# A change to a kernel

A Trainium2 kernel in Tile for eight cores. Each change is traced through the code before it is run; then its result is given, and at the end why.

## The inputs

From the reference program:

~~~python
kernel_name = 'mk_prb_d1_jaxref_r4_e6328b'
~~~

The reference program's inputs, by name, type and shape, before any split over the cores:

~~~text
L0_attn_x: bfloat16 [2, 2048, 256]
L0_attn_W_in: bfloat16 [256, 1024]
L0_attn_conv_w: bfloat16 [4, 1, 512]
L0_attn_conv_b: bfloat16 [512]
L0_attn_W_x: bfloat16 [512, 96]
L0_attn_W_dt: bfloat16 [64, 512]
L0_attn_b_dt: bfloat16 [512]
L0_attn_A_log: bfloat16 [512, 16]
L0_attn_D: bfloat16 [512]
L0_attn_W_out: bfloat16 [512, 256]
L0_ffn_gate_w: bfloat16 [15, 256]
L0_ffn_fc1_w: bfloat16 [15, 512, 256]
L0_ffn_fc1_b: bfloat16 [15, 512]
L0_ffn_geglu_mult: bfloat16 [15, 256]
L0_ffn_fc2_w: bfloat16 [15, 256, 256]
L0_ffn_fc2_b: bfloat16 [15, 256]
L0_ffn_s_fc1_w: bfloat16 [1024, 256]
L0_ffn_s_fc1_b: bfloat16 [1024]
L0_ffn_s_geglu_mult: bfloat16 [512]
L0_ffn_s_fc2_w: bfloat16 [256, 512]
L0_ffn_s_fc2_b: bfloat16 [256]
~~~

## The kernel

This version passes the check below.

~~~python
from contextlib import ExitStack
import numpy as np
import concourse.bass as bass
from concourse import mybir
BF = mybir.dt.bfloat16
F32 = mybir.dt.float32
ACT = mybir.ActivationFunctionType
ALU = mybir.AluOpType
ENG = mybir.EngineType
GROUPS = [list(range(8))]
ALL8 = ("core_a", "core_b", "hbm")
E = 15
NS = 16
def input_shard_spec():
    return {
        "L0_attn_A_log": (("core_b", "hbm"), None),
        "L0_ffn_fc1_w": (None, ("core_b", "hbm"), None),
        "L0_ffn_fc2_w": (None, ("core_b", "hbm"), None),
        "L0_ffn_s_fc1_w": (ALL8, None),
        "L0_ffn_s_fc2_w": (ALL8, None),
    }
def kernel(tc, ins, outs):
    nc = tc.nc
    with ExitStack() as ctx:
        ctx.enter_context(tc.manual_schedule(engines={ENG.PE, ENG.Activation, ENG.DVE, ENG.Pool, ENG.SP}))
        body(tc, nc, ins, outs, ctx)
def body(tc, nc, ins, outs, ctx):
    x = ins["L0_attn_x"]
    out = outs[0]
    const = ctx.enter_context(tc.sbuf_pool(name="const", bufs=1))
    dram = ctx.enter_context(tc.tile_pool(name="dram", bufs=1, space=bass.MemoryType.DRAM))
    accp = ctx.enter_context(tc.psum_pool(name="accp", bufs=1))
    psp = ctx.enter_context(tc.psum_pool(name="psp", bufs=4))
    yps = ctx.enter_context(tc.psum_pool(name="yps", bufs=2))
    ffp = ctx.enter_context(tc.sbuf_pool(name="ffp", bufs=3))
    cbp = ctx.enter_context(tc.sbuf_pool(name="cbp", bufs=4))
    fctx = ExitStack()
    front = fctx.enter_context(tc.sbuf_pool(name="front", bufs=1))
    def ps(shape, dt, name):
        return psp.tile(shape, dt, name=name, tag="ps")
    def ps2(shape, dt, name):
        return yps.tile(shape, dt, name=name, tag="py")
    win = front.tile([128, 2, 512], BF, name="win")
    win2 = const.tile([128, 2, 512], BF, name="win2")
    s1r = front.tile([128, 256], BF, name="s1r")
    s2r = front.tile([32, 512], BF, name="s2r")
    gw = front.tile([15, 256], BF, name="gw")
    wx = front.tile([128, 4, 96], BF, name="wx")
    nc.sync.dma_start(out=s1r[:], in_=ins["L0_ffn_s_fc1_w"][:, :])
    nc.scalar.dma_start(out=gw[:], in_=ins["L0_ffn_gate_w"][:, :])
    ident = const.tile([128, 128], BF, name="ident")
    nc.gpsimd.memset(ident[:], 0.0)
    nc.gpsimd.affine_select(out=ident[:], in_=ident[:], compare_op=ALU.not_equal, fill=1.0,
                            base=0, pattern=[[-1, 128]], channel_multiplier=1)
    v1 = front.tile([56, 128], BF, name="v1")
    nc.gpsimd.dma_start(out=v1[0:16, :], in_=ins["L0_attn_conv_w"].rearrange("k o (m p) -> (k o m) p", p=128))
    nc.gpsimd.dma_start(out=v1[16:20, :], in_=ins["L0_attn_conv_b"].rearrange("(m p) -> m p", p=128))
    pid = nc.partition_id()
    q = pid % 4
    b = pid // 4
    xt = const.tile([128, 4, 256], BF, name="xt")
    xv = x.rearrange("b (c q p) d -> q b c p d", c=4, q=4)
    nc.sync.dma_start(out=xt[:], in_=xv[bass.ds(q, 1), bass.ds(b, 1)].rearrange("q b c p d -> p (q b c) d"))
    xh = front.tile([12, 256], BF, name="xh")
    xrows = x.rearrange("b t d -> (b t) d")
    r0 = b * 2048 + q * 128
    for c in range(4):
        rr = bass.ds((r0 + 4093) % 4096, 3) if c == 0 else bass.ds(r0 + (c * 512 - 3), 3)
        (nc.scalar if c < 2 else nc.gpsimd).dma_start(out=xh[3 * c:3 * c + 3, :], in_=xrows[rr, :])
    tab = np.ones((8, 12, 1), np.float32)
    tab[0, 0:3] = 0.0
    tab[4, 0:3] = 0.0
    masks = nc.inline_tensor(tab, name="halo_masks")
    hm = front.tile([12, 1], F32, name="hm")
    nc.scalar.dma_start(out=hm[:], in_=masks[bass.ds(pid, 1)].rearrange("a p o -> (a p) o"))
    nc.gpsimd.dma_start(out=v1[40:56, :], in_=ins["L0_ffn_geglu_mult"][bass.ds(b * 7, 8)].rearrange("e (m p) -> (e m) p", p=128))
    nc.gpsimd.dma_start(out=v1[20:24, :], in_=ins["L0_attn_b_dt"].rearrange("(m p) -> m p", p=128))
    nc.gpsimd.dma_start(out=v1[24:28, :], in_=ins["L0_attn_D"].rearrange("(m p) -> m p", p=128))
    nc.gpsimd.dma_start(out=v1[28:36, :], in_=ins["L0_ffn_s_fc1_b"].rearrange("(m p) -> m p", p=128))
    nc.gpsimd.dma_start(out=v1[36:40, :], in_=ins["L0_ffn_s_geglu_mult"].rearrange("(m p) -> m p", p=128))
    fc1r = front.tile([128, 8, 256], BF, name="fc1r")
    fc2r = front.tile([128, 4, 256], BF, name="fc2r")
    f1 = ins["L0_ffn_fc1_w"]
    f2 = ins["L0_ffn_fc2_w"]
    def load_half(hf):
        nc.sync.dma_start(out=fc1r[:, 4 * hf:4 * hf + 4, :], in_=f1[bass.ds(b * 7 + 4 * hf, 4)].rearrange("e r d -> r e d"))
        nc.sync.dma_start(out=fc2r[:, 2 * hf:2 * hf + 2, :],
                          in_=f2[bass.ds(b * 7 + 4 * hf, 4)].rearrange("e d f -> (e d) f").rearrange("(i p) f -> p i f", p=128))
    winv = ins["L0_attn_W_in"].rearrange("(k p) n -> p k n", p=128)
    nc.sync.dma_start(out=win[:], in_=winv[:, :, 0:512])
    nc.sync.dma_start(out=s2r[:], in_=ins["L0_ffn_s_fc2_w"][:, :])
    load_half(0)
    nc.sync.dma_start(out=wx[:], in_=ins["L0_attn_W_x"].rearrange("(m p) n -> p m n", p=128))
    wdt = front.tile([64, 512], BF, name="wdt")
    nc.sync.dma_start(out=wdt[:], in_=ins["L0_attn_W_dt"][:, :])
    alog = front.tile([128, NS], BF, name="alog")
    nc.sync.dma_start(out=alog[:], in_=ins["L0_attn_A_log"][:, :])
    v2 = front.tile([60, 128], BF, name="v2")
    nc.sync.dma_start(out=v2[:], in_=ins["L0_ffn_fc1_b"].rearrange("e (m p) -> (e m) p", p=128))
    wout = const.tile([128, 4, 256], BF, name="wout")
    nc.sync.dma_start(out=wout[:], in_=ins["L0_attn_W_out"].rearrange("(m p) n -> p m n", p=128))
    load_half(1)
    nc.sync.dma_start(out=win2[:], in_=winv[:, :, 512:1024])
    b2 = front.tile([16, 256], BF, name="b2")
    nc.sync.dma_start(out=b2[0:15, :], in_=ins["L0_ffn_fc2_b"][:, :])
    nc.sync.dma_start(out=b2[15:16, :], in_=ins["L0_ffn_s_fc2_b"].rearrange("(o n) -> o n", o=1))
    st = front.tile([128, 5, 6], F32, name="st")
    mv = front.tile([128, 5, 2], F32, name="mv")
    rstd = front.tile([128, 4], F32, name="rstd")
    rsth = front.tile([12, 1], F32, name="rsth")
    xn = front.tile([128, 4, 256], BF, name="xn")
    xnh = front.tile([12, 256], BF, name="xnh")
    comb = front.tile([128, 4, 16], BF, name="comb")
    nc.vector.memset(comb[:, :, 15:16], 1.0)
    for c in range(4):
        nc.vector.bn_stats(out=st[:, c, :], in_=xt[:, c, :])
    for c in range(4):
        nc.vector.bn_aggr(out=mv[:, c, :], in_=st[:, c, :])
    nc.vector.tensor_scalar(out=rstd[:], in0=mv[:, 0:4, 1], scalar1=1e-5, scalar2=None, op0=ALU.add)
    nc.scalar.activation(out=rstd[:], in_=rstd[:], func=ACT.Sqrt)
    nc.vector.bn_stats(out=st[0:12, 4, :], in_=xh[:])
    nc.vector.reciprocal(out=rstd[:], in_=rstd[:])
    for c in range(4):
        nc.vector.tensor_scalar(out=xn[:, c, :], in0=xt[:, c, :], scalar1=mv[:, c, 0:1], scalar2=rstd[:, c:c + 1],
                                op0=ALU.subtract, op1=ALU.mult)
        if c == 0:
            nc.vector.bn_aggr(out=mv[0:12, 4, :], in_=st[0:12, 4, :])
        elif c == 1:
            nc.vector.tensor_scalar(out=rsth[:], in0=mv[0:12, 4, 1:2], scalar1=1e-5, scalar2=None, op0=ALU.add)
            nc.scalar.activation(out=rsth[:], in_=rsth[:], func=ACT.Sqrt)
    nc.vector.reciprocal(out=rsth[:], in_=rsth[:])
    nc.vector.tensor_tensor(out=rsth[:], in0=rsth[:], in1=hm[:], op=ALU.mult)
    nc.vector.tensor_scalar(out=xnh[:], in0=xh[:], scalar1=mv[0:12, 4, 0:1], scalar2=rsth[:],
                            op0=ALU.subtract, op1=ALU.mult)
    stage = [const.tile([128, 1152 if i == 0 else 768], BF, name="stage%d" % i) for i in range(4)]
    wag = [const.tile([128, 8, 1152 if i == 0 else 768], BF, name="wag%d" % i) for i in range(4)]
    vt = const.tile([128, 56], F32, name="vt")
    mult = vt[:, 40:56].rearrange("p (e k) -> p k e", k=2)
    pss = ps([128, 384], BF, "pss")
    for k in range(2):
        nc.tensor.transpose(pss[:, k * 128:(k + 1) * 128], s1r[:, k * 128:(k + 1) * 128], ident[:])
    pg = ps2([128, 2, 16], BF, "pg")
    for k in range(2):
        nc.tensor.transpose(pg[:, k, 0:15], gw[:, k * 128:(k + 1) * 128], ident[0:15, 0:15])
    gT = front.tile([128, 2, 15], BF, name="gT")
    nc.scalar.copy(out=gT[:], in_=pg[:, :, 0:15])
    def piece_transposes(i):
        pp = ps([128, 768], BF, "pp")
        for k in range(2):
            for e in range(2):
                o = (k * 2 + e) * 128
                nc.tensor.transpose(pp[:, o:o + 128], fc1r[:, 2 * i + e, k * 128:(k + 1) * 128], ident[:])
        for k in range(2):
            nc.tensor.transpose(pp[:, 512 + k * 128:640 + k * 128], fc2r[:, i, k * 128:(k + 1) * 128], ident[:])
        return pp
    def piece_store(i, pp):
        off = 384 if i == 0 else 0
        nc.scalar.copy(out=stage[i][:, off:off + 512], in_=pp[:, 0:512])
        nc.vector.tensor_tensor(out=stage[i][:, off + 512:off + 768].rearrange("p (k e f) -> p k e f", k=2, e=2),
                                in0=pp[:, 512:768].rearrange("p (k e f) -> p k e f", k=2, e=2),
                                in1=mult[:, :, 2 * i:2 * i + 2].unsqueeze(3).to_broadcast([128, 2, 2, 64]), op=ALU.mult)
    xnT = const.tile([128, 2, 4, 131], BF, name="xnT")
    pt = ps([128, 2, 4, 128], BF, "pt")
    for c in range(4):
        for k in range(2):
            nc.tensor.transpose(pt[:, k, c, :], xn[:, c, k * 128:(k + 1) * 128], ident[:])
    ph = ps2([128, 2, 4, 3], BF, "ph")
    for k in range(2):
        nc.tensor.transpose(ph[:, k, :, :].rearrange("p c t -> p (c t)"), xnh[:, k * 128:(k + 1) * 128], ident[0:12, 0:12])
    pv1 = ps2([128, 56], BF, "pv1")
    nc.tensor.transpose(pv1[:], v1[:], ident[0:56, 0:56])
    nc.scalar.copy(out=xnT[:, 1, :, 3:131], in_=pt[:, 1])
    nc.vector.tensor_copy(out=xnT[:, 0, :, 3:131], in_=pt[:, 0])
    nc.vector.tensor_copy(out=xnT[:, :, :, 0:3], in_=ph[:])
    nc.vector.tensor_copy(out=vt[:], in_=pv1[:])
    diag = front.tile([128, 16, 128], BF, name="diag")
    xs = front.tile([128, 4, 4, 131], BF, name="xs")
    u = const.tile([128, 4, 512], BF, name="u")
    sres = const.tile([128, 4, 512], BF, name="sres")
    ex = front.tile([128, 4, 2, 4, 2, 128], BF, name="ex")
    for m in range(4):
        for k in range(4):
            i = k * 4 + m
            (nc.vector if m == 0 else nc.gpsimd).tensor_scalar(out=diag[:, i, :], in0=ident[:], scalar1=vt[:, i:i + 1],
                                                              scalar2=None, op0=ALU.mult)
    plg = ps2([128, 4, 16], F32, "plg")
    for m in range(4):
        for hh in range(2):
            pi = ps([128, 2, 131], F32, "pi")
            for k in range(2):
                nc.tensor.matmul(pi[:], win[:, k, m * 128:(m + 1) * 128], xnT[:, k, 2 * hh:2 * hh + 2, :],
                                 start=(k == 0), stop=(k == 1))
            if hh == 0:
                nc.scalar.copy(out=xs[:, m, 0:2, :], in_=pi[:])
            else:
                nc.vector.tensor_copy(out=xs[:, m, 2:4, :], in_=pi[:])
        if m == 0:
            for k in range(4):
                nc.tensor.transpose(pss[:, 256 + k * 32:288 + k * 32], s2r[:, k * 128:(k + 1) * 128], ident[0:32, 0:32])
            nc.scalar.copy(out=stage[0][:, 0:256], in_=pss[:, 0:256])
            nc.vector.tensor_tensor(out=stage[0][:, 256:384].rearrange("p (k f) -> p k f", k=4),
                                    in0=pss[:, 256:384].rearrange("p (k f) -> p k f", k=4),
                                    in1=vt[:, 36:40].unsqueeze(2).to_broadcast([128, 4, 32]), op=ALU.mult)
    pp0 = piece_transposes(0)
    piece_store(0, pp0)
    for c in range(4):
        for k in range(2):
            nc.tensor.matmul(plg[:, c, 0:15], xnT[:, k, c, 3:131], gT[:, k, :], start=(k == 0), stop=(k == 1))
    cc0 = tc.collective(replica_groups=GROUPS, shared_outs=[wag[0][:]], sems=1)
    with cc0 as cc:
        inc = cc.remote_dma_broadcast_einops(wag[0][:], stage[0][:], remote_sem=cc.sems[0], repeat="R p f -> S p R f")
        cc.wait_inc(cc.sems[0], inc, acquire=[wag[0][:]])
    bcd = dram.tile([32, 4, 8, 128], BF, name="bcd")
    cbd = dram.tile([16, 512], BF, name="cbd")
    ogd = dram.tile([8, 128, 3, 256], BF, name="ogd")
    rx1 = dram.tile([128, 3, 8, 2, 128], BF, name="rx1")
    yrd = [dram.tile([128, 8, 128], BF, name="yrd%d" % c) for c in range(3)]
    rx0 = const.tile([128, 8, 2, 128], BF, name="rx0")
    yr3 = const.tile([128, 8, 128], BF, name="yr3")
    og = const.tile([128, 8, 256], BF, name="og")
    cc = ctx.enter_context(tc.collective(
        replica_groups=GROUPS, sems=12,
        shared_outs=[bcd[:], rx0[:], rx1[:], ogd[:], og[:], yr3[:]] + [t[:] for t in wag[1:]] + [t[:] for t in yrd]))
    sem_ids = iter(range(12))
    def send(dst, src, **pattern):
        sem = cc.sems[next(sem_ids)]
        inc = cc.remote_dma_broadcast_einops(dst, src, remote_sem=sem, **pattern)
        cc.wait_inc(sem, inc, acquire=[dst])
    def send_weights(i):
        send(wag[i][:], stage[i][:], repeat="R p f -> S p R f")
    lg = front.tile([128, 4, 15], F32, name="lg")
    t8 = front.tile([128, 4, 8], F32, name="t8")
    nm = front.tile([128, 4], F32, name="nm")
    el = front.tile([128, 4, 15], F32, name="el")
    se = front.tile([128, 4], F32, name="se")
    den = front.tile([128, 4], F32, name="den")
    combf = front.tile([128, 4, 15], F32, name="combf")
    negA = const.tile([128, NS], F32, name="negA")
    px = ps2([96, 512], F32, "px")
    for m in range(4):
        pc = ps([128, 4, 128], F32, "pc")
        for k in range(4):
            nc.tensor.matmul(pc[:], diag[:, k * 4 + m, :], xs[:, m, :, k:k + 128], start=(k == 0), stop=(k == 3))
        nc.scalar.activation(out=u[:, m, :], in_=pc[:].rearrange("p c t -> p (c t)"), func=ACT.Silu, bias=vt[:, 16 + m:17 + m])
        if m >= 2:
            nc.tensor.matmul(px[:], wx[:, m - 2, :], u[:, m - 2, :], start=(m == 2), stop=False)
    for m in range(2, 4):
        nc.tensor.matmul(px[:], wx[:, m, :], u[:, m, :], start=False, stop=(m == 3))
    nc.vector.tensor_copy(out=lg[:], in_=plg[:, :, 0:15])
    for c in range(4):
        nc.vector.max(out=t8[:, c, :], in_=lg[:, c, :])
    nc.vector.tensor_scalar(out=nm[:], in0=t8[:, :, 0], scalar1=-1.0, scalar2=None, op0=ALU.mult)
    xdbl = front.tile([96, 512], BF, name="xdbl")
    nc.vector.tensor_copy(out=xdbl[0:64], in_=px[0:64])
    nc.vector.tensor_copy(out=xdbl[64:96], in_=px[64:96])
    send(bcd[:], xdbl[64:96, :].rearrange("n (c i) -> n c i", c=4), repeat="R n c i -> S n c R i")
    pds = []
    for m in range(4):
        pd = ps([128, 512], F32, "pd")
        nc.tensor.matmul(pd[:], wdt[:, m * 128:(m + 1) * 128], xdbl[0:64, :], start=True, stop=True)
        pds.append(pd)
    for lo, hi in ((0, 1), (1, 4)):
        for m in range(4):
            nc.scalar.activation(out=ex[:, lo:hi, 0, m, 0, :], in_=pds[m][:, lo * 128:hi * 128].rearrange("p (c i) -> p c i", i=128),
                                 func=ACT.Softplus, bias=vt[:, 20 + m:21 + m])
    uv = u[:].rearrange("p m (c i) -> p c m i", c=4)
    for c in range(4):
        nc.vector.tensor_tensor(out=ex[:, c, 0, :, 1, :], in0=ex[:, c, 0, :, 0, :], in1=uv[:, c], op=ALU.mult)
        nc.vector.tensor_copy(out=ex[:, c, 1], in_=ex[:, c, 0])
    send(rx0[:], ex[:, 0].rearrange("p b m a i -> p (b m) a i"), rearrange="R p S a i -> S p R a i")
    for c in range(4):
        nc.scalar.activation(out=el[:, c, :], in_=lg[:, c, :], func=ACT.Exp, bias=nm[:, c:c + 1], accum_out=se[:, c:c + 1])
    nc.scalar.activation(out=negA[:], in_=alog[:], func=ACT.Exp)
    nc.vector.tensor_scalar(out=negA[:], in0=negA[:], scalar1=-1.0, scalar2=None, op0=ALU.mult)
    for c in range(4):
        nc.vector.scalar_tensor_tensor(out=combf[:, c, :], in0=lg[:, c, :], scalar=t8[:, c, 2:3], in1=el[:, c, :],
                                       op0=ALU.is_ge, op1=ALU.mult, accum_out=den[:, c:c + 1])
    nc.vector.scalar_tensor_tensor(out=den[:], in0=se[:], scalar=1e-20, in1=den[:], op0=ALU.mult, op1=ALU.add)
    nc.vector.reciprocal(out=den[:], in_=den[:])
    nc.vector.tensor_tensor(out=comb[:, :, 0:15], in0=combf[:], in1=den[:].unsqueeze(2).to_broadcast([128, 4, 15]), op=ALU.mult)
    pcb = ps2([16, 4, 128], BF, "pcb")
    for c in range(4):
        nc.tensor.transpose(pcb[:, c, :], comb[:, c, :], ident[:])
    cbT = front.tile([16, 512], BF, name="cbT")
    nc.vector.tensor_copy(out=cbT[:], in_=pcb[:].rearrange("e c t -> e (c t)"))
    nc.gpsimd.dma_start(out=cbd[:], in_=cbT[:])
    acc = accp.tile([128, 4, 256], F32, name="acc")
    for c in range(4):
        nc.tensor.matmul(acc[:, c, :], cbT[:, c * 128:(c + 1) * 128], b2[:], start=(c % 2 == 0), stop=False, skip_group_check=True)
    pv2 = ps2([128, 60], BF, "pv2")
    nc.tensor.transpose(pv2[:], v2[:], ident[0:60, 0:60])
    fb = const.tile([128, 60], F32, name="fb")
    nc.vector.tensor_copy(out=fb[:], in_=pv2[:])
    wod = const.tile([128, 4, 256], BF, name="wod")
    for m in range(4):
        nc.gpsimd.tensor_scalar(out=wod[:, m, :], in0=wout[:, m, :], scalar1=vt[:, 24 + m:25 + m], scalar2=None, op0=ALU.mult)
    pps = [piece_transposes(i) for i in range(1, 4)]
    for i in range(1, 4):
        piece_store(i, pps[i - 1])
    send(rx1[:], ex[:, 1:4].rearrange("p c b m a i -> p c (b m) a i"), rearrange="R p c S a i -> S p c R a i")
    send_weights(1)
    def wslot(e):
        hf, i = (0, e) if e < 8 else (1, e - 7)
        return wag[i // 2], (384 if i < 2 else 0), hf, i % 2
    def w1(e, mm, k):
        t, off, hf, i = wslot(e)
        o = off + (k * 2 + i) * 128
        return t[:, hf * 4 + mm, o:o + 128]
    def w2(e, k):
        t, off, hf, i = wslot(e)
        o = off + 512 + (k * 2 + i) * 64
        return t[:, hf * 4:hf * 4 + 4, o:o + 64]
    class Unit:
        def __init__(self, lw1, lw2, bias, e):
            self.lw1, self.lw2, self.bias, self.e = lw1, lw2, bias, e
        def load(self):
            if self.e is not None:
                self.cb = cbp.tile([128, 512], BF, name="cb")
                nc.sync.dma_start(out=self.cb[:], in_=cbd[self.e:self.e + 1, :].to_broadcast([128, 512]))
        def fc1(self):
            self.gl = ffp.tile([128, 2, 512], BF, name="gl")
            self.xh = ffp.tile([128, 2, 512], BF, name="fxh")
            for part, dst, func in ((2, self.gl, ACT.Gelu), (0, self.xh, ACT.Identity)):
                for j in range(2):
                    p = ps([128, 4, 128], F32, "pf")
                    for k in range(2):
                        nc.tensor.matmul(p[:], self.lw1(part + j, k), xnT[:, k, :, 3:131], start=(k == 0), stop=(k == 1))
                    nc.scalar.activation(out=dst[:, j, :], in_=p[:].rearrange("p c t -> p (c t)"), func=func, bias=self.bias(part + j))
        def mul(self):
            nc.vector.tensor_tensor(out=self.gl[:], in0=self.gl[:], in1=self.xh[:], op=ALU.mult)
        def weigh(self):
            if self.e is not None:
                nc.gpsimd.tensor_tensor(out=self.gl[:], in0=self.gl[:], in1=self.cb[:].unsqueeze(1).to_broadcast([128, 2, 512]), op=ALU.mult)
        def fc2(self):
            nr = 8 if self.e is None else 4
            for c in range(4):
                for j in range(2):
                    nc.tensor.matmul(acc[:, c, :].rearrange("p (r d) -> p r d", r=nr), self.gl[:, j, c * 128:(c + 1) * 128],
                                     self.lw2(j), start=False, stop=False, skip_group_check=True)
    units = []
    for s in range(2):
        units.append(Unit(lambda mm, k, s=s: wag[0][:, (mm // 2) * 4 + 2 * s + mm % 2, k * 128:(k + 1) * 128],
                          lambda k, s=s: wag[0][:, :, 256 + (2 * s + k) * 32:256 + (2 * s + k) * 32 + 32],
                          lambda mm, s=s: vt[:, 28 + (mm // 2) * 4 + 2 * s + mm % 2:29 + (mm // 2) * 4 + 2 * s + mm % 2], None))
    for e in (0, 1, 7, 8, 2, 3, 9, 10, 4, 5, 11, 12, 6, 13, 14):
        units.append(Unit(lambda mm, k, e=e: w1(e, mm, k), lambda k, e=e: w2(e, k),
                          lambda mm, e=e: fb[:, e * 4 + mm:e * 4 + mm + 1], e))
    fctx.close()
    bcp = ctx.enter_context(tc.sbuf_pool(name="bcp", bufs=3, reuse_waits="tile"))
    scp = ctx.enter_context(tc.sbuf_pool(name="scp", bufs=4, reuse_waits="tile"))
    dap = ctx.enter_context(tc.sbuf_pool(name="dap", bufs=4, reuse_waits="tile"))
    dlp = ctx.enter_context(tc.sbuf_pool(name="dlp", bufs=2, reuse_waits="tile"))
    hlast = const.tile([128, NS], BF, name="hlast")
    b4 = b * 4
    S = 16
    bcs = {}
    dls = {}
    das = {}
    hs = {}
    pys = {}
    def load_bc(s):
        c, g = s // 4, s % 4
        bb = bcp.tile([128, 4, 512], BF, name="bb")
        cm = bcp.tile([128, 4, 512], BF, name="cm")
        for t, o in ((bb, 0), (cm, 16)):
            nc.sync.dma_start(out=t[:].rearrange("p n (r i) -> p n r i", r=4),
                              in_=bcd[o + 4 * g:o + 4 * g + 4, c, bass.ds(b4, 4), :].unsqueeze(0).to_broadcast([128, 4, 4, 128]))
        bcs[s] = (bb, cm)
    def pick(c):
        dl = dlp.tile([128, 512], BF, name="dl")
        du = dlp.tile([128, 512], BF, name="du")
        for a, t in ((0, dl), (1, du)):
            tv = t[:].rearrange("p (r i) -> p r i", r=4)
            if c == 0:
                nc.vector.tensor_copy(out=tv, in_=rx0[:, bass.ds(b4, 4), a, :])
            else:
                nc.sync.dma_start(out=tv, in_=rx1[:, c - 1, bass.ds(b4, 4), a, :])
        dls[c] = (dl, du)
    def exps(s):
        c, g = s // 4, s % 4
        da = dap.tile([128, 4, 512], F32, name="da")
        for i in range(4):
            n = 4 * g + i
            nc.scalar.activation(out=da[:, i, :], in_=dls[c][0][:], func=ACT.Exp, scale=negA[:, n:n + 1])
        das[s] = da
    def binput(s):
        bb = bcs[s][0]
        nc.vector.tensor_tensor(out=bb[:], in0=bb[:], in1=dls[s // 4][1][:].unsqueeze(1).to_broadcast([128, 4, 512]), op=ALU.mult)
    def scan(s):
        c, g = s // 4, s % 4
        bb = bcs[s][0]
        h = scp.tile([128, 4, 512], BF, name="h")
        hs[s] = h
        for i in range(4):
            n = 4 * g + i
            nc.vector.tensor_tensor_scan(out=h[:, i, :], data0=das[s][:, i, :], data1=bb[:, i, :],
                                         initial=0.0 if c == 0 else hlast[:, n:n + 1], op0=ALU.mult, op1=ALU.add)
            if i == 1 and s + 1 < S:
                binput(s + 1)
            if s == S - 1 and i == 2:
                obs_send()
    def hsave(s):
        c, g = s // 4, s % 4
        if c < 3:
            nc.vector.tensor_copy(out=hlast[:, 4 * g:4 * g + 4], in_=hs[s][:, :, 511])
    def hc(s):
        h, cm = hs[s], bcs[s][1]
        if s < S - 1:
            nc.gpsimd.tensor_tensor(out=h[:], in0=h[:], in1=cm[:], op=ALU.mult)
        else:
            for i in range(3):
                nc.gpsimd.tensor_tensor(out=h[:, i], in0=h[:, i], in1=cm[:, i], op=ALU.mult)
            nc.vector.tensor_tensor(out=h[:, 3], in0=h[:, 3], in1=cm[:, 3], op=ALU.mult)
    def ysum(s):
        c, g = s // 4, s % 4
        if g == 0:
            pys[c] = ps2([128, 512], F32, "py")
        for i in range(4):
            nc.tensor.matmul(pys[c][:], ident[:], hs[s][:, i, :], start=(g == 0 and i == 0), stop=(g == 3 and i == 3))
    def yexchange(c):
        ys = dlp.tile([128, 2, 4, 128], BF, name="ys")
        pv = pys[c][:].rearrange("p (r i) -> p r i", r=4)
        nc.scalar.copy(out=ys[:, 0], in_=pv)
        if c == 3:
            nc.vector.tensor_copy(out=ys[:, 1], in_=pv)
        else:
            nc.scalar.copy(out=ys[:, 1], in_=pv)
        send((yr3 if c == 3 else yrd[c])[:], ys[:].rearrange("p d r i -> p (d r) i"), rearrange="R p S i -> S p R i")
    def ygate(c):
        yg = dlp.tile([128, 4, 128], BF, name="yg")
        if c == 3:
            src = yr3[:, bass.ds(b4, 4), :]
        else:
            nc.sync.dma_start(out=yg[:], in_=yrd[c][:, bass.ds(b4, 4), :])
            src = yg[:]
        nc.vector.tensor_tensor(out=yg[:], in0=src, in1=sres[:, :, c * 128:(c + 1) * 128], op=ALU.mult)
        for m in range(4):
            nc.tensor.matmul(acc[:, c, :], yg[:, m, :], wout[:, m, :], start=False, stop=(m == 3), skip_group_check=True)
    outv = out.rearrange("b (c q p) d -> c p b q d", c=4, q=4)
    def obs_send():
        obs = dlp.tile([128, 3, 256], BF, name="obs")
        nc.vector.tensor_tensor(out=obs[:], in0=acc[:, 0:3, :], in1=xt[:, 0:3, :], op=ALU.add)
        send(ogd[:], obs[:], repeat="R p c f -> S R p c f")
        for c in range(3):
            for bb_ in range(2):
                nc.sync.dma_start(out=outv[c, :, bb_], in_=ogd[4 * bb_:4 * bb_ + 4, :, c, :].rearrange("q p d -> p q d"))
    def residual_gate():
        for m in range(4):
            pr = ps([128, 4, 128], F32, "pr")
            for k in range(2):
                nc.tensor.matmul(pr[:], win2[:, k, m * 128:(m + 1) * 128], xnT[:, k, :, 3:131], start=(k == 0), stop=(k == 1))
            nc.scalar.activation(out=sres[:, m, :], in_=pr[:].rearrange("p c t -> p (c t)"), func=ACT.Silu)
    def skip_path():
        nc.vector.tensor_tensor(out=u[:], in0=u[:], in1=sres[:], op=ALU.mult)
        for c in range(4):
            for m in range(4):
                nc.tensor.matmul(acc[:, c, :], u[:, m, c * 128:(c + 1) * 128], wod[:, m, :], start=False, stop=False, skip_group_check=True)
    fc1_at = {0: [0, 1], 3: [2, 3], 4: [4, 5], 6: [6, 7], 7: [8, 9], 9: [10, 11], 10: [12, 13], 12: [14, 15], 13: [16]}
    exp_at = {1: [2, 3, 4], 4: [5, 6, 7], 7: [8, 9, 10], 10: [11, 12, 13], 13: [14, 15]}
    mul_at = {1: [0, 1], 4: [2, 3], 5: [4, 5], 7: [6, 7], 8: [8, 9], 10: [10, 11], 11: [12, 13], 13: [14, 15], 14: [16]}
    load_bc(0)
    load_bc(1)
    load_bc(2)
    pick(0)
    binput(0)
    exps(0)
    exps(1)
    for s in range(S):
        if s == S - 1:
            for i in mul_at.get(s - 1, ()):
                units[i].fc2()
        scan(s)
        hsave(s)
        hc(s)
        if s >= 1:
            ysum(s - 1)
        for i in fc1_at.get(s, ()):
            units[i].load()
            units[i].fc1()
        if s == 1:
            pick(1)
        for t in exp_at.get(s, ()):
            exps(t)
        if s == 2:
            residual_gate()
        for i in mul_at.get(s, ()):
            units[i].mul()
            units[i].weigh()
        for i in mul_at.get(s - 1, ()) if s < S - 1 else ():
            units[i].fc2()
        if s == 5:
            skip_path()
        if s % 4 == 0 and s:
            yexchange(s // 4 - 1)
        if s % 4 == 2 and s > 4:
            ygate(s // 4 - 1)
        if s in (3, 7):
            pick((s + 1) // 4 + 1)
        if s in (1, 3):
            send_weights((s + 3) // 2)
        if s + 3 < S:
            load_bc(s + 3)
    ysum(S - 1)
    yexchange(3)
    ygate(3)
    ob = dlp.tile([128, 256], BF, name="ob")
    nc.vector.tensor_tensor(out=ob[:], in0=acc[:, 3, :], in1=xt[:, 3, :], op=ALU.add)
    send(og[:], ob[:], repeat="R p f -> S p R f")
    for bb_ in range(2):
        nc.scalar.dma_start(out=outv[3, :, bb_], in_=og[:, 4 * bb_:4 * bb_ + 4, :])
~~~

## The check

Each version is built for the chip and then run in the instruction-level simulator with its race detector on. The run must end, and the outputs must be finite and agree with the reference within bounds. A version can fail by a data race, a semaphore race, a deadlock, NaN or inf, wrong values, a read of memory that it has not written, or a refusal by the build. The simulator fills memory that was never written with NaN and refuses most reads of bytes that still belong to an earlier tile. Tile gives a tile its slot at its first write; tiles of one tag take their slots in the order in which the code first writes them, while other ready work may be reordered; a deadlock over slots is found when the kernel is built. The race detector takes semaphore waits and drains, with what follows from them, as order. Queue order serves between TensorE's matmuls and transposes, except in the row-tile case below; on another engine it does not order a compute instruction's write after an earlier compute instruction's read, whatever the distance. It also counts as data races, when nothing orders them, two engines on one PSUM bank and 32-partition quadrant, reads included; two matmuls from different row tiles of one tiling mode into one bank and quadrant; and two Pool instructions in which different Q7 cores both read or both write the same 16 partitions, the cores being counted from each operand's start partition. A wait on an engine's compute instruction covers its earlier compute instructions. Most reads of SBUF or PSUM bytes last written under another tensor's name are refused, padding included.

## Change 1, to the kernel above

~~~diff
--- before.py
+++ after.py
@@ -101,7 +101,7 @@
     nc.sync.dma_start(out=wout[:], in_=ins["L0_attn_W_out"].rearrange("(m p) n -> p m n", p=128))
     load_half(1)
     nc.sync.dma_start(out=win2[:], in_=winv[:, :, 512:1024])
-    b2 = front.tile([16, 256], BF, name="b2")
+    b2 = const.tile([16, 256], BF, name="b2")
     nc.sync.dma_start(out=b2[0:15, :], in_=ins["L0_ffn_fc2_b"][:, :])
     nc.sync.dma_start(out=b2[15:16, :], in_=ins["L0_ffn_s_fc2_b"].rearrange("(o n) -> o n", o=1))
     st = front.tile([128, 5, 6], F32, name="st")
@@ -110,7 +110,7 @@
     rsth = front.tile([12, 1], F32, name="rsth")
     xn = front.tile([128, 4, 256], BF, name="xn")
     xnh = front.tile([12, 256], BF, name="xnh")
-    comb = front.tile([128, 4, 16], BF, name="comb")
+    comb = const.tile([128, 4, 16], BF, name="comb")
     nc.vector.memset(comb[:, :, 15:16], 1.0)
     for c in range(4):
         nc.vector.bn_stats(out=st[:, c, :], in_=xt[:, c, :])
@@ -145,7 +145,7 @@
     gT = front.tile([128, 2, 15], BF, name="gT")
     nc.scalar.copy(out=gT[:], in_=pg[:, :, 0:15])
     def piece_transposes(i):
-        pp = ps([128, 768], BF, "pp")
+        pp = (ps if i == 0 else ps2)([128, 768], BF, "pp")
         for k in range(2):
             for e in range(2):
                 o = (k * 2 + e) * 128
@@ -155,7 +155,10 @@
         return pp
     def piece_store(i, pp):
         off = 384 if i == 0 else 0
-        nc.scalar.copy(out=stage[i][:, off:off + 512], in_=pp[:, 0:512])
+        if i == 0:
+            nc.scalar.copy(out=stage[i][:, off:off + 512], in_=pp[:, 0:512])
+        else:
+            nc.vector.tensor_copy(out=stage[i][:, off:off + 512], in_=pp[:, 0:512])
         nc.vector.tensor_tensor(out=stage[i][:, off + 512:off + 768].rearrange("p (k e f) -> p k e f", k=2, e=2),
                                 in0=pp[:, 512:768].rearrange("p (k e f) -> p k e f", k=2, e=2),
                                 in1=mult[:, :, 2 * i:2 * i + 2].unsqueeze(3).to_broadcast([128, 2, 2, 64]), op=ALU.mult)
@@ -177,7 +180,8 @@
     xs = front.tile([128, 4, 4, 131], BF, name="xs")
     u = const.tile([128, 4, 512], BF, name="u")
     sres = const.tile([128, 4, 512], BF, name="sres")
-    ex = front.tile([128, 4, 2, 4, 2, 128], BF, name="ex")
+    ex0 = front.tile([128, 1, 2, 4, 2, 128], BF, name="ex0")
+    ex1 = const.tile([128, 3, 2, 4, 2, 128], BF, name="ex1")
     for m in range(4):
         for k in range(4):
             i = k * 4 + m
@@ -228,13 +232,13 @@
         cc.wait_inc(sem, inc, acquire=[dst])
     def send_weights(i):
         send(wag[i][:], stage[i][:], repeat="R p f -> S p R f")
-    lg = front.tile([128, 4, 15], F32, name="lg")
-    t8 = front.tile([128, 4, 8], F32, name="t8")
-    nm = front.tile([128, 4], F32, name="nm")
-    el = front.tile([128, 4, 15], F32, name="el")
-    se = front.tile([128, 4], F32, name="se")
-    den = front.tile([128, 4], F32, name="den")
-    combf = front.tile([128, 4, 15], F32, name="combf")
+    lg = const.tile([128, 4, 15], F32, name="lg")
+    t8 = const.tile([128, 4, 8], F32, name="t8")
+    nm = const.tile([128, 4], F32, name="nm")
+    el = const.tile([128, 4, 15], F32, name="el")
+    se = const.tile([128, 4], F32, name="se")
+    den = const.tile([128, 4], F32, name="den")
+    combf = const.tile([128, 4, 15], F32, name="combf")
     negA = const.tile([128, NS], F32, name="negA")
     px = ps2([96, 512], F32, "px")
     for m in range(4):
@@ -254,6 +258,8 @@
     nc.vector.tensor_copy(out=xdbl[0:64], in_=px[0:64])
     nc.vector.tensor_copy(out=xdbl[64:96], in_=px[64:96])
     send(bcd[:], xdbl[64:96, :].rearrange("n (c i) -> n c i", c=4), repeat="R n c i -> S n c R i")
+    pp1 = piece_transposes(1)
+    piece_store(1, pp1)
     pds = []
     for m in range(4):
         pd = ps([128, 512], F32, "pd")
@@ -261,32 +267,21 @@
         pds.append(pd)
     for lo, hi in ((0, 1), (1, 4)):
         for m in range(4):
-            nc.scalar.activation(out=ex[:, lo:hi, 0, m, 0, :], in_=pds[m][:, lo * 128:hi * 128].rearrange("p (c i) -> p c i", i=128),
+            nc.scalar.activation(out=(ex1 if lo else ex0)[:, :, 0, m, 0, :], in_=pds[m][:, lo * 128:hi * 128].rearrange("p (c i) -> p c i", i=128),
                                  func=ACT.Softplus, bias=vt[:, 20 + m:21 + m])
     uv = u[:].rearrange("p m (c i) -> p c m i", c=4)
-    for c in range(4):
-        nc.vector.tensor_tensor(out=ex[:, c, 0, :, 1, :], in0=ex[:, c, 0, :, 0, :], in1=uv[:, c], op=ALU.mult)
-        nc.vector.tensor_copy(out=ex[:, c, 1], in_=ex[:, c, 0])
-    send(rx0[:], ex[:, 0].rearrange("p b m a i -> p (b m) a i"), rearrange="R p S a i -> S p R a i")
-    for c in range(4):
-        nc.scalar.activation(out=el[:, c, :], in_=lg[:, c, :], func=ACT.Exp, bias=nm[:, c:c + 1], accum_out=se[:, c:c + 1])
-    nc.scalar.activation(out=negA[:], in_=alog[:], func=ACT.Exp)
-    nc.vector.tensor_scalar(out=negA[:], in0=negA[:], scalar1=-1.0, scalar2=None, op0=ALU.mult)
-    for c in range(4):
-        nc.vector.scalar_tensor_tensor(out=combf[:, c, :], in0=lg[:, c, :], scalar=t8[:, c, 2:3], in1=el[:, c, :],
-                                       op0=ALU.is_ge, op1=ALU.mult, accum_out=den[:, c:c + 1])
-    nc.vector.scalar_tensor_tensor(out=den[:], in0=se[:], scalar=1e-20, in1=den[:], op0=ALU.mult, op1=ALU.add)
-    nc.vector.reciprocal(out=den[:], in_=den[:])
-    nc.vector.tensor_tensor(out=comb[:, :, 0:15], in0=combf[:], in1=den[:].unsqueeze(2).to_broadcast([128, 4, 15]), op=ALU.mult)
-    pcb = ps2([16, 4, 128], BF, "pcb")
-    for c in range(4):
-        nc.tensor.transpose(pcb[:, c, :], comb[:, c, :], ident[:])
-    cbT = front.tile([16, 512], BF, name="cbT")
-    nc.vector.tensor_copy(out=cbT[:], in_=pcb[:].rearrange("e c t -> e (c t)"))
-    nc.gpsimd.dma_start(out=cbd[:], in_=cbT[:])
-    acc = accp.tile([128, 4, 256], F32, name="acc")
-    for c in range(4):
-        nc.tensor.matmul(acc[:, c, :], cbT[:, c * 128:(c + 1) * 128], b2[:], start=(c % 2 == 0), stop=False, skip_group_check=True)
+    def finish_ex(c):
+        e = ex0[:, 0] if c == 0 else ex1[:, c - 1]
+        nc.vector.tensor_tensor(out=e[:, 0, :, 1, :], in0=e[:, 0, :, 0, :], in1=uv[:, c], op=ALU.mult)
+        nc.vector.tensor_copy(out=e[:, 1], in_=e[:, 0])
+    finish_ex(0)
+    send(rx0[:], ex0[:, 0].rearrange("p b m a i -> p (b m) a i"), rearrange="R p S a i -> S p R a i")
+    pp2 = piece_transposes(2)
+    piece_store(2, pp2)
+    for c in range(1, 4):
+        finish_ex(c)
+    pp3 = piece_transposes(3)
+    piece_store(3, pp3)
     pv2 = ps2([128, 60], BF, "pv2")
     nc.tensor.transpose(pv2[:], v2[:], ident[0:60, 0:60])
     fb = const.tile([128, 60], F32, name="fb")
@@ -294,13 +289,28 @@
     wod = const.tile([128, 4, 256], BF, name="wod")
     for m in range(4):
         nc.gpsimd.tensor_scalar(out=wod[:, m, :], in0=wout[:, m, :], scalar1=vt[:, 24 + m:25 + m], scalar2=None, op0=ALU.mult)
-    pps = [piece_transposes(i) for i in range(1, 4)]
-    for i in range(1, 4):
-        piece_store(i, pps[i - 1])
-    send(rx1[:], ex[:, 1:4].rearrange("p c b m a i -> p c (b m) a i"), rearrange="R p c S a i -> S p c R a i")
-    send_weights(1)
+    nc.scalar.activation(out=negA[:], in_=alog[:], func=ACT.Exp)
+    nc.vector.tensor_scalar(out=negA[:], in0=negA[:], scalar1=-1.0, scalar2=None, op0=ALU.mult)
+    for c in range(4):
+        nc.scalar.activation(out=el[:, c, :], in_=lg[:, c, :], func=ACT.Exp, bias=nm[:, c:c + 1], accum_out=se[:, c:c + 1])
+    acc = accp.tile([128, 4, 256], F32, name="acc")
+    def routing():
+        for c in range(4):
+            nc.vector.scalar_tensor_tensor(out=combf[:, c, :], in0=lg[:, c, :], scalar=t8[:, c, 2:3], in1=el[:, c, :],
+                                           op0=ALU.is_ge, op1=ALU.mult, accum_out=den[:, c:c + 1])
+        nc.vector.scalar_tensor_tensor(out=den[:], in0=se[:], scalar=1e-20, in1=den[:], op0=ALU.mult, op1=ALU.add)
+        nc.vector.reciprocal(out=den[:], in_=den[:])
+        nc.vector.tensor_tensor(out=comb[:, :, 0:15], in0=combf[:], in1=den[:].unsqueeze(2).to_broadcast([128, 4, 15]), op=ALU.mult)
+        pcb = ps2([16, 4, 128], BF, "pcb")
+        for c in range(4):
+            nc.tensor.transpose(pcb[:, c, :], comb[:, c, :], ident[:])
+        cbT = const.tile([16, 512], BF, name="cbT")
+        nc.vector.tensor_copy(out=cbT[:], in_=pcb[:].rearrange("e c t -> e (c t)"))
+        nc.gpsimd.dma_start(out=cbd[:], in_=cbT[:])
+        for c in range(4):
+            nc.tensor.matmul(acc[:, c, :], cbT[:, c * 128:(c + 1) * 128], b2[:], start=(c % 2 == 0), stop=False, skip_group_check=True)
     def wslot(e):
-        hf, i = (0, e) if e < 8 else (1, e - 7)
+        hf, i = (0, e) if e < 7 else (1, e - 7)
         return wag[i // 2], (384 if i < 2 else 0), hf, i % 2
     def w1(e, mm, k):
         t, off, hf, i = wslot(e)
@@ -318,8 +328,8 @@
                 self.cb = cbp.tile([128, 512], BF, name="cb")
                 nc.sync.dma_start(out=self.cb[:], in_=cbd[self.e:self.e + 1, :].to_broadcast([128, 512]))
         def fc1(self):
-            self.gl = ffp.tile([128, 2, 512], BF, name="gl")
-            self.xh = ffp.tile([128, 2, 512], BF, name="fxh")
+            self.gl = ffp.tile([128, 2, 512], BF, name="gl", bufs=5)
+            self.xh = ffp.tile([128, 2, 512], BF, name="fxh", bufs=3)
             for part, dst, func in ((2, self.gl, ACT.Gelu), (0, self.xh, ACT.Identity)):
                 for j in range(2):
                     p = ps([128, 4, 128], F32, "pf")
@@ -427,7 +437,7 @@
             nc.scalar.copy(out=ys[:, 1], in_=pv)
         send((yr3 if c == 3 else yrd[c])[:], ys[:].rearrange("p d r i -> p (d r) i"), rearrange="R p S i -> S p R i")
     def ygate(c):
-        yg = dlp.tile([128, 4, 128], BF, name="yg")
+        yg = dlp.tile([128, 4, 128], BF, name="yg", bufs=1)
         if c == 3:
             src = yr3[:, bass.ds(b4, 4), :]
         else:
@@ -438,7 +448,7 @@
             nc.tensor.matmul(acc[:, c, :], yg[:, m, :], wout[:, m, :], start=False, stop=(m == 3), skip_group_check=True)
     outv = out.rearrange("b (c q p) d -> c p b q d", c=4, q=4)
     def obs_send():
-        obs = dlp.tile([128, 3, 256], BF, name="obs")
+        obs = dlp.tile([128, 3, 256], BF, name="obs", bufs=1)
         nc.vector.tensor_tensor(out=obs[:], in0=acc[:, 0:3, :], in1=xt[:, 0:3, :], op=ALU.add)
         send(ogd[:], obs[:], repeat="R p c f -> S R p c f")
         for c in range(3):
@@ -455,9 +465,9 @@
         for c in range(4):
             for m in range(4):
                 nc.tensor.matmul(acc[:, c, :], u[:, m, c * 128:(c + 1) * 128], wod[:, m, :], start=False, stop=False, skip_group_check=True)
-    fc1_at = {0: [0, 1], 3: [2, 3], 4: [4, 5], 6: [6, 7], 7: [8, 9], 9: [10, 11], 10: [12, 13], 12: [14, 15], 13: [16]}
-    exp_at = {1: [2, 3, 4], 4: [5, 6, 7], 7: [8, 9, 10], 10: [11, 12, 13], 13: [14, 15]}
-    mul_at = {1: [0, 1], 4: [2, 3], 5: [4, 5], 7: [6, 7], 8: [8, 9], 10: [10, 11], 11: [12, 13], 13: [14, 15], 14: [16]}
+    fc1_at = {0: [0, 1], 2: [2, 3], 4: [4, 5], 5: [6, 7], 7: [8, 9], 8: [10, 11], 10: [12, 13], 11: [14, 15, 16]}
+    exp_at = {1: [2, 3, 4], 3: [5, 6, 7], 6: [8, 9, 10], 9: [11, 12, 13], 12: [14, 15]}
+    mul_at = {1: [0, 1], 4: [2, 3], 6: [4, 5], 7: [6, 7], 9: [8, 9], 10: [10, 11], 12: [12, 13], 13: [14, 15], 14: [16]}
     load_bc(0)
     load_bc(1)
     load_bc(2)
@@ -466,28 +476,29 @@
     exps(0)
     exps(1)
     for s in range(S):
-        if s == S - 1:
-            for i in mul_at.get(s - 1, ()):
-                units[i].fc2()
+        for i in mul_at.get(s - 1, ()):
+            units[i].fc2()
         scan(s)
         hsave(s)
         hc(s)
-        if s >= 1:
-            ysum(s - 1)
+        if s == 0:
+            routing()
         for i in fc1_at.get(s, ()):
             units[i].load()
             units[i].fc1()
+        if s >= 1:
+            ysum(s - 1)
+        if s == 0:
+            send(rx1[:], ex1[:].rearrange("p c b m a i -> p c (b m) a i"), rearrange="R p c S a i -> S p c R a i")
         if s == 1:
             pick(1)
         for t in exp_at.get(s, ()):
             exps(t)
-        if s == 2:
+        if s == 1:
             residual_gate()
         for i in mul_at.get(s, ()):
             units[i].mul()
             units[i].weigh()
-        for i in mul_at.get(s - 1, ()) if s < S - 1 else ():
-            units[i].fc2()
         if s == 5:
             skip_path()
         if s % 4 == 0 and s:
@@ -496,14 +507,14 @@
             ygate(s // 4 - 1)
         if s in (3, 7):
             pick((s + 1) // 4 + 1)
-        if s in (1, 3):
-            send_weights((s + 3) // 2)
+        if s in (2, 4, 6):
+            send_weights(s // 2)
         if s + 3 < S:
             load_bc(s + 3)
     ysum(S - 1)
     yexchange(3)
     ygate(3)
-    ob = dlp.tile([128, 256], BF, name="ob")
+    ob = dlp.tile([128, 256], BF, name="ob", bufs=1)
     nc.vector.tensor_tensor(out=ob[:], in0=acc[:, 3, :], in1=xt[:, 3, :], op=ALU.add)
     send(og[:], ob[:], repeat="R p f -> S p R f")
     for bb_ in range(2):
~~~

### Trace

1. The diff in order.
- `b2`, `comb`, then `lg`, `t8`, `nm`, `el`, `se`, `den`, `combf` move from `front` to `const`.
- Pieces 1 to 3 take `pp` from `yps` tag `py`; their first 512 columns are copied by DVE.
- `ex` splits into `ex0` (front, chunk 0) and `ex1` (const, chunks 1 to 3).
- Pieces 1 to 3 are interleaved among the `pds`/`finish_ex` work.
- Routing becomes a function run at s=0; `cbT` goes to const.
- `wslot` splits at `e < 7`.
- `gl` gets 5 slots, `fxh` 3; `yg`, `obs`, `ob` get 1.
- `fc1_at`, `exp_at`, `mul_at` change. `fc2` precedes `scan`, `ysum` follows `fc1`, the `rx1` send moves to s=0, `residual_gate` to s=1, weight sends to s=2, 4, 6.

2. Lifetimes past `fctx.close()`. Routing reads `lg, t8, el, se, den, combf, comb, b2, ident`, all const now. `comb` column 15 is set by `memset(comb[:, :, 15:16], 1.0)`, the rest by the `tensor_tensor` in routing; `nm`, `t8` and `el` are written before the loop. `alog`, `v2`, `xdbl`, `wdt` and `ex0` stay in front, and their last readers are emitted before the close. `cbT` is created in const after later pools open, as `hlast` already is. Nothing reads a closed tile.

3. Shapes of the split. For (0,1) the target is `ex0[:, :, 0, m, 0, :]`, [128,1,128], from 128 columns; for (1,4) it is `ex1`, [128,3,128], from 384. `finish_ex(c)` uses `ex1[:, c - 1]`, so c=1,2,3 fill all three chunks, both copies of the `b` dimension. The send at s=0 has the old shape. Every byte sent is written.

4. Does expert 7 get the wrong weights? Cores with b=0 load experts 0..7 and those with b=1 load 7..14, from `f1[bass.ds(b * 7 + 4 * hf, 4)]`. Expert 7 sits both at (0,7) and at (1,0); `mult` also starts at `b * 7`. Now e=7 gives `wag[0]`, hf 1, slot 0. Units 2..5 (e=0,1,7,8) use `wag[0]`; units 6..9 use `wag[1]`, sent at s=2 and first read at s=5; 10..13 use `wag[2]`, sent at 4, read at 8; 14..16 use `wag[3]`, sent at 6, read at 11. Same values, arrived in order.

5. PSUM. `pp` is 768 × 2 = 1536 bytes, one bank. The `py` order is pg A, ph B, pv1 A, plg B, px A, pp1 B, pp2 A, pp3 B, pv2 A, pcb B, pys[0] A, pys[1] B. `lg` is copied from plg and `xdbl` from px before pp1, so both slots are freed by earlier DVE work. DVE alone reads pp1..3. The start matmuls on `acc` come at s=0; the first `fc2` is at s=2, so no later clear hits a partial sum.

6. Semaphores: bcd, rx0, rx1, three weight sends, three `yrd`, ogd, `yr3`, og make 12, matching `sems=12`. Each destination is sent once.

7. SBUF total in the loop, bytes per partition. Old const: win2 2048, ident 256, xt 2048, wout 2048, stages 6912, wags 55296, vt 224, xnT 2112 padded, u 4096, sres 4096, rx0 4096, yr3 2048, og 4096, negA 64, fb 256, wod 2048, hlast 32: 91776. Added: ex1 12288, b2 512, cbT 1024, comb 128, lg, el, combf 768, t8 128, nm, se, den 96: 14944, giving 106720. ffp 10240 + 6144, cbp 4096: 127200. bcp 24576: 151776. scp 16384: 168160. dap 4 × 8192: 200928. dlp: dl, du 4096, ys 4096, yg 1024, obs 1536, ob 512: 212192. The Trainium skill's SBUF page gives about 208 KiB usable, about 212,800. It fits by about 600 bytes, on the padding assumed. Front is small beside the pools that replace it.

8. Do the schedules supply each scan? exps 2-4 come at s=1, 5-7 at 3, 8-10 at 6, 11-13 at 9, 14-15 at 12, each before its scan. With four `da` slots, exps(7) waits scan(3), exps(10) scan(6), exps(13) scan(9): all already emitted. `dl` for chunk 2 is picked at s=3, after exps(3) and binput(3); chunk 3 at s=7, after binput(7). Nothing is missing.

9. Slot waits on `gl` (unit u needs fc2(u-5)). u7 at s=5 needs fc2(2), first in s=5. u9 at 7 needs fc2(4), first in 7. u11 at 8 needs fc2(6); u13 at 10 needs fc2(8); u15 and u16 at 11 need fc2(10) and fc2(11). All precede, because `fc2` was moved up.

10. Slot waits on `fxh` (u needs mul(u-3)) point forward in places. u5 at s=4 needs mul(2) at s=4, behind scan(4). u7 at 5 needs mul(4) at 6, behind scan(6), whose `da` came at s=3. u11 at 8 needs mul(8) at 9, behind scan(9), whose `da` came at s=6. u15 at 11 needs mul(12) at 12, behind scan(12), exps at 9. In each case DVE reaches the mul without anything ACT issues after the stalled write.

11. Worst case, s=11: ACT stalls on u15's `fxh`, so u15 holds two `ps` banks and u16's Gelu matmuls take the other two; PE stalls inside fc1(16), before ysum(10). Does scan(11) or scan(12) need that PE work? Their `h` slots are those of h(7) and h(8), released by ysum(7) at s=8 and ysum(8) at s=9, both before. bb(12) and bb(13) were loaded at s=9 and 10. mul(12) runs, ACT resumes, PE follows. No cycle.

12. SP at s=11: u16's `cb` is the fifth after u12's, so its load waits weigh(12) at s=12. Behind it sits load_bc(14), first needed by binput(14) in scan(13). weigh(12) needs hc(12) and mul(12) only, both free. At s=8 the `yrd[1]` send needs `ys` from ACT, behind u11, which waits mul(8); scan(9) needs bb(9), bb(10) and h(5)'s slot, all free. No cycle.

13. Single slots: `yg` for chunk c waits the previous chunk's gate matmuls, four steps earlier; `obs` and `ob` are made once. The last fc2(16) precedes scan(15), so `obs_send` sees complete sums for chunks 0 to 2; ygate(2) is at s=14.

14. Weighing: no certain fault appears. The riskiest new wait is the s=11 stall, closed by ysum(8) standing at s=9; the tightest number is SBUF, about 600 bytes clear. The forecast is a pass, with space or an unseen slot cycle as the residual risk.

Verdict before the run: it passes the check (chance of passing: 80 in 100).

### Result

The version passed the check.

## Why change 1 passed

A near version read memory that it had not written, or went out of bounds:

~~~text
concourse.bass_interp.WorkerFailure: Worker process crashed during simulation: 3 (exit code 1), 5 (exit code 1), 6 (exit code 1), 7 (exit code 1), 8 (exit code 1)
Worker 3 raised RuntimeError: Attempt to read data for sbuf tensor wag3_214 (id: 38) accessed memory that's uninitialized
(The other workers' errors are in this exception's `raised`, and on stderr.)
~~~

From that version to this one:

~~~diff
--- before.py
+++ after.py
@@ -311,5 +311,5 @@
             nc.tensor.matmul(acc[:, c, :], cbT[:, c * 128:(c + 1) * 128], b2[:], start=(c % 2 == 0), stop=False, skip_group_check=True)
     def wslot(e):
-        hf, i = (0, e) if e < 8 else (1, e - 7)
+        hf, i = (0, e) if e < 7 else (1, e - 7)
         return wag[i // 2], (384 if i < 2 else 0), hf, i % 2
     def w1(e, mm, k):
~~~

Expert 7 is where it could have broken. `load_half` with `b * 7` puts it in two places: slot 7 of the b=0 cores (`wag[3]`) and slot 0 of the b=1 cores (`wag[0]`). The change moves the send of `wag[3]` to s=6 (`if s in (2, 4, 6): send_weights(s // 2)`), while e=7 is unit 4, whose `fc1` runs at s=4 (`4: [4, 5]`). With `if e < 7`, unit 4 reads `wag[0]`, filled by the collective ahead of the loop. `wag[3]` is then first read by unit 14 (e=6) at s=11.

The near version differs only in `if e < 8`. There e=7 gives (0, 7), so unit 4 reads `wag[3]` two trips before its send. The message names that tensor: `wag3_214` "accessed memory that's uninitialized". It does not name the reading instruction; likely it is unit 4's first `fc1` matmul.

The deciding rule is a settled fact about the collectives: of the accesses of the `acquire=` buffers, `cc.wait_inc` holds only the later ones. A read emitted at s=4 gets no wait from a send announced at s=6. The kernel before the change also had `e < 8`; what protected it was `if s in (1, 3): send_weights((s + 3) // 2)`, which sent `wag[3]` at s=3, before unit 4 at s=4.

On a chip. No chip run of this version is shown, and a pass in the simulator leaves that open.

The trace in hindsight. The forecast was right. Step 4 decided it: it placed e=7 at `wag[0]`, hf 1, slot 0, and set the sends at s=2, 4, 6 before the first reads at s=5, 8, 11; the recount agrees.

Step 12 is false in "the fifth after u12's": u16 is the fourth after u12, though with four `cb` slots the wait on weigh(12) stands. Step 13 is false in "four steps earlier" for c=3: ygate(2) is at s=14 and ygate(3) follows the s=15 trip.

Step 7's 212192 bytes recounts; its padding and limit were assumed, and the pass settles that the build finds space. The pass also settles the slot waits of steps 9 to 12.

To carry over. When broadcasts are moved later in a schedule, map every reader's index to its buffer and check that the first read is emitted after that buffer's send and `wait_inc`, above all for an item stored in two places.
